# A change to a kernel

A Trainium2 kernel in raw Bass. Each change is traced through the code before it is run; then its result is given, and at the end why.

## The inputs

The reference program's inputs, by name, type and shape:

~~~text
x: float32 [4, 256, 256]
ctx_512: float32 [4, 256, 64]
L0_attn_Wq: float32 [256, 256]
L0_attn_bq: float32 [256]
L0_attn_Bq: float32 [16, 256]
L0_attn_Aq: float32 [256, 16]
L0_attn_Wk: float32 [256, 256]
L0_attn_bk: float32 [256]
L0_attn_Bk: float32 [16, 256]
L0_attn_Ak: float32 [256, 16]
L0_attn_Wv: float32 [256, 256]
L0_attn_bv: float32 [256]
L0_attn_Bv: float32 [16, 256]
L0_attn_Av: float32 [256, 16]
L0_attn_Wo: float32 [256, 256]
L0_attn_bo: float32 [256]
L0_attn_Bo: float32 [16, 256]
L0_attn_Ao: float32 [256, 16]
L0_xattn_Wq: float32 [2048, 256]
L0_xattn_w_kc_q: float32 [16, 128, 192]
L0_xattn_w_kc_kv: float32 [16, 128, 64]
L0_xattn_W_qr: float32 [16, 192, 64]
L0_xattn_W_kr: float32 [16, 64, 64]
L0_xattn_Wo: float32 [256, 2048]
L0_ffn_w_gate: float32 [1024, 256]
L0_ffn_w_up: float32 [1024, 256]
L0_ffn_w_down: float32 [256, 1024]
L0_ffn_ln_weight: float32 [1024]
L1_attn_qkv_w: float32 [768, 256]
L1_attn_qkv_b: float32 [768]
L1_attn_out_w: float32 [256, 256]
L1_attn_out_b: float32 [256]
L1_attn_alibi_slopes: float32 [16]
L1_ffn_gate_w: float32 [8, 256]
L1_ffn_w1: float32 [8, 128, 256]
L1_ffn_w2: float32 [8, 256, 128]
L1_ffn_w3: float32 [8, 128, 256]
L1_ffn_ws1: float32 [128, 256]
L1_ffn_ws2: float32 [256, 128]
L1_ffn_ws3: float32 [128, 256]
~~~

## The kernel

This version passes the check below. Parts that the changes do not touch are left out, as marked.

~~~python
from contextlib import ExitStack
import numpy as np
import concourse.bass as bass
from concourse import mybir
F32 = mybir.dt.float32
BF16 = mybir.dt.bfloat16
U32 = mybir.dt.uint32
ALU = mybir.AluOpType
ACT = mybir.ActivationFunctionType
AX = mybir.AxisListType
P = 128
BATCH, SEQ, DIM = 4, 256, 256
# ... lines 13 to 16 left out
QT = SEQ // P
# ... lines 18 to 27 left out
ITEMS = 8
TERMS = 6
SCOLS = 32
class Signal:
    def __init__(self, sem):
        self.sem = sem
        self.base = 0
    def at(self, n):
        return n + self.base
    def done(self, n):
        self.base += n
# ... lines 39 to 48 left out
def load_stage(c):
    nc, io = c.nc, c.io
    c.ps = c.ctx.enter_context(nc.psum_tensor("ps", [P, 8, BANK], F32))
# ... lines 52 to 55 left out
    c.qs = c.sbuf("qs", [P, ITEMS, 4, SEQ], BF16)
    c.ks = c.sbuf("ks", [P, ITEMS, 4, SEQ], BF16)
# ... lines 58 to 61 left out
    with nc.Block() as block:
# ... lines 63 to 67 left out
        def _(pool):
            for k, (tile, value) in enumerate(((c.qs[:, :, :, :].bitcast(F32), 0.0),
# ... lines 70 to 80 left out
def layer_norm(c, name, want_t=True):
    nc = c.nc
    with ExitStack() as st:
# ... lines 84 to 90 left out
        with nc.Block() as block:
# ... lines 92 to 112 left out
            def _(act):
                act.wait_ge(var_done.sem, var_done.at(1))
                act.activation(std[:, :], std[:, :], ACT.Sqrt).then_inc(std_done.sem, 1)
                if want_t:
                    for k in (0, 2):
                        act.wait_ge(tr_done.sem, tr_done.at(k + 1))
                        act.activation(c.xnT[:, k % 2, (k // 2) * BANK:(k // 2 + 1) * BANK],
                                       c.ps[:, k, :], ACT.Copy).then_inc(ev_done.sem, 1)
# ... lines 121 to 135 left out
        for s, n in ((stats_done, TT), (mv_done, TT), (var_done, 1), (std_done, 1), (rstd_done, 1),
                     (xn_done, TT), (tr_done, 4 if want_t else 0), (ev_done, 4 if want_t else 0)):
            s.done(n)
# ... lines 139 to 169 left out
def store_stack(sp, w, dst, parts, stored):
    for k, part in enumerate(((0, 0, 0, 1, 1, 2), (0, 1, 2, 0, 1, 0))[w]):
        sp.dma_start(dst[:, k], parts[:, part, :]).then_inc(stored.sem, 16)
def qkv_stage(c, st, name, wq, wk, wv, bias_io, scr_q, scr_k):
    nc, io = c.nc, c.io
    v = st.enter_context(nc.sbuf_tensor(f"{name}_v", [P, TT, DIM], F32))
    with ExitStack() as tmp:
# ... lines 177 to 183 left out
        vproj, v_done, stored = c.counter("qkv_vproj"), c.counter("qkv_v"), c.counter("qkv_stored")
        groups = [(w, ot, half) for w in range(2) for ot in range(DT) for half in range(HALF)]
        NG = len(groups)
        with nc.Block() as block:
            @block.sync
            def _(sp):
                sp.dma_start(bcol[:, :, :], io[bias_io + "_col"]).then_inc(bias_in.sem, 16)
                sp.dma_start(bv[:, :], io[bias_io][2:3, :].broadcast_to([P, DIM])).then_inc(bias_in.sem, 16)
                for k in range(2 * DT):
                    w, ot = divmod(k, DT)
                    sp.wait_ge(lo_done.sem, lo_done.at(HALF * (k + 1)))
                    store_stack(sp, w, (scr_q, scr_k)[w][8 * ot:8 * ot + 8], parts[:, w, ot, :, :],
                                stored)
                sp.wait_ge(stored.sem, stored.at(16 * TERMS * 2 * DT))
                sp.wait_ge(v_done.sem, v_done.at(TT // 2))
            @block.gpsimd
            def _(pool):
                for g, (w, ot, half) in enumerate(groups):
                    cols = slice(half * BANK, (half + 1) * BANK)
                    pool.wait_ge(mid_done.sem, mid_done.at(g + 1))
                    pool.tensor_tensor(parts[:, w, ot, 2, cols], rest[:, g % 2, :], parts[:, w, ot, 1, cols],
                                       ALU.subtract).then_inc(lo_done.sem, 1)
            @block.tensor
            def _(pe):
                for g, (w, ot, half) in enumerate(groups):
                    if g >= 4:
                        pe.wait_ge(rest_done.sem, rest_done.at(g - 3))
                    for dt in range(DT):
                        mm = pe.matmul(c.ps[:, g % 4, :], (wq, wk)[w][:, dt, ot * P:(ot + 1) * P],
                                       c.xnT[:, dt, half * BANK:(half + 1) * BANK],
                                       start=(dt == 0), stop=(dt == DT - 1))
                    mm.then_inc(proj.sem, 1)
                for t in range(TT):
                    for dt in range(DT):
                        mm = pe.matmul(c.ps[:, 4 + t // 2, (t % 2) * DIM:(t % 2 + 1) * DIM],
                                       c.xnT[:, dt, t * P:(t + 1) * P], wv[:, dt, :],
                                       start=(dt == 0), stop=(dt == DT - 1))
                    if t % 2:
                        mm.then_inc(vproj.sem, 1)
            @block.scalar
            def _(act):
                act.wait_ge(bias_in.sem, bias_in.at(32))
                for g, (w, ot, half) in enumerate(groups + [(None, None, None)]):
                    if g < NG:
                        act.wait_ge(proj.sem, proj.at(g + 1))
                        act.activation(parts[:, w, ot, 0, half * BANK:(half + 1) * BANK], c.ps[:, g % 4, :],
                                       ACT.Identity, bias=bcol[:, w, ot:ot + 1]).then_inc(hi_done.sem, 1)
                    if g >= 1:
                        w, ot, half = groups[g - 1]
                        act.wait_ge(rest_done.sem, rest_done.at(g))
                        act.activation(parts[:, w, ot, 1, half * BANK:(half + 1) * BANK],
                                       rest[:, (g - 1) % 2, :], ACT.Copy).then_inc(mid_done.sem, 1)
            @block.vector
            def _(dve):
                dve.wait_ge(bias_in.sem, bias_in.at(32))
                for g, (w, ot, half) in enumerate(groups):
                    dve.wait_ge(hi_done.sem, hi_done.at(g + 1))
                    if g >= 2:
                        dve.wait_ge(lo_done.sem, lo_done.at(g - 1))
                    dve.scalar_tensor_tensor(rest[:, g % 2, :], c.ps[:, g % 4, :], bcol[:, w, ot:ot + 1],
                                             parts[:, w, ot, 0, half * BANK:(half + 1) * BANK],
                                             ALU.add, ALU.subtract).then_inc(rest_done.sem, 1)
                for k in range(TT // 2):
                    dve.wait_ge(vproj.sem, vproj.at(k + 1))
                    dve.tensor_tensor(v[:, 2 * k:2 * k + 2, :],
                                      c.ps[:, 4 + k, :].rearrange("p (t o) -> p t o", t=2),
                                      bv[:, :].unsqueeze(1).broadcast_to([P, 2, DIM]), ALU.add)\
                        .then_inc(v_done.sem, 1)
        bias_in.done(32)
        for s in (proj, hi_done, rest_done, mid_done, lo_done):
            s.done(NG)
        vproj.done(TT // 2)
        v_done.done(TT // 2)
        stored.done(16 * TERMS * 2 * DT)
    return v
def attention_stage(c, name, hd, shared_k, scale, v, scr_q, scr_k, av_all, alibi=False):
    nc, io = c.nc, c.io
    rows = TERMS * hd
    s_rows = P - 2
    per_seq = 8 if shared_k else 4
# ... lines 264 to 272 stand in the diff
        qs = c.qs
        ks = c.ks[:, :, 0:NK, :]
        vs = sb("vs", [P, ITEMS, QT, NK, SCOLS])
        pt = sb("pt", [P, 2, QT, 4 * SEQ])
        one8 = sb("one8", [P, 4 * QT])
        nm = sb("nm", [P, ITEMS, 4 * QT])
        nms = sb("nms", [P, ITEMS, 2, 4 * QT], BF16)
        mT = sb("mT", [MAXR, ITEMS, P], BF16)
        if alibi:
            slope = sb("slope", [16, 2])
            wide = sb("wide", [16, 3, SEQ])
            pos = sb("pos", [16, SEQ])
            sl = sb("sl", [16, 9, SEQ], BF16)
            maskb = sb("maskb", [P, 3, BANK], BF16)
            maskf = sb("maskf", [P, 3, BANK])
        filled, fill_in = c.counter("at_filled"), c.counter("at_fill_in")
        al, al_in = c.counter("at_alibi"), c.counter("at_alibi_in")
        in_q = [c.counter(f"at_in{i}") for i in range(ITEMS)]
        m_in = [c.counter(f"at_m{i}") for i in range(ITEMS)]
        v_in = c.counter("at_v_in")
        s_done, mx_done = c.counter("at_s"), c.counter("at_mx")
        nh_done, nl_done = c.counter("at_nh"), c.counter("at_nl")
        tr_done, mt_done = c.counter("at_tr"), c.counter("at_mt")
        st_done, exp_done = c.counter("at_st"), c.counter("at_exp")
        av_done, out_done = c.counter("at_av"), c.counter("at_out")
        AL_STEPS = 10
# ... lines 299 to 304 stand in the diff
                if alibi:
                    sp.dma_start(slope[:, 0:1], io["slopes"]).then_inc(al_in.sem, 16)
                    sp.dma_start(pos[:, :], io["pos"].broadcast_to([16, SEQ])).then_inc(al_in.sem, 16)
                    sp.dma_start(maskf[:, :, :], io["masks"]).then_inc(al_in.sem, 16)
                    sp.wait_ge(al.sem, al.at(AL_STEPS))
                    sp.dma_start(c.scr_al.rearrange("k h q -> h k q"), sl[:, :, :]).then_inc(al_in.sem, 16)
                    sp.wait_ge(al_in.sem, al_in.at(64))
                    for i in range(0, ITEMS, per_seq):
                        slots = slice(i, i + per_seq)
                        for dst, first in ((qs, 0), (ks, 3)):
                            sp.dma_start(dst[rows:rows + 6, slots],
                                         c.scr_al[first:first + 6].rearrange("k (s h) q -> k s h q", s=per_seq))\
                                .then_inc(fill_in.sem, 16)
                with sp.Fori(0, N_ITER) as it:
                    for i in range(ITEMS):
                        n = it * ITEMS + i
                        toks = bass.ds(seq_of(it, i) * SEQ, SEQ)
                        hg = i % per_seq
                        sp.wait_ge(st_done.sem, st_done.at(2 * n + 2))
                        for dst, scr, heads in ((qs, scr_q, 4), (ks, scr_k, NK)):
                            sp.dma_start(dst[0:rows, i, :, :], scr[heads * hg:heads * (hg + 1), :, :, toks]
                                         .rearrange("h k d q -> (k d) h q")).then_inc(in_q[i].sem, 16)
            @block.gpsimd
            def _(pool):
                pool.memset(vs[:, :, :, :, :], 1.0).then_inc(filled.sem, 1)
                pool.memset(one8[:, :], 1.0).then_inc(filled.sem, 1)
                pool.wait_ge(filled.sem, filled.at(2))
                with pool.Fori(0, N_ITER) as it:
                    for i in range(ITEMS):
                        n = it * ITEMS + i
                        pool.wait_ge(av_done.sem, av_done.at(n + 1))
                        pool.wait_ge(filled.sem, filled.at(1))
                        hg = i % per_seq
                        pool.tensor_copy(vs[:, i, :, :, 0:hd],
                                         v[:, bass.ds(seq_of(it, i) * QT, QT), hg * NK * hd:(hg + 1) * NK * hd]
                                         .rearrange("p t (h d) -> p t h d", h=NK)).then_inc(v_in.sem, 1)
                        pool.wait_ge(mx_done.sem, mx_done.at(4 * n + 4))
                        pool.tensor_tensor(nms[:, i, 0, :], nm[:, i, :], one8[:, :], ALU.mult)\
                            .then_inc(nh_done.sem, 1)
                        pool.wait_ge(nh_done.sem, nh_done.at(n + 1))
                        pool.tensor_tensor(nms[:, i, 1, :], nm[:, i, :], nms[:, i, 0, :],
                                           ALU.subtract).then_inc(nl_done.sem, 1)
            @block.vector
            def _(dve):
                dve.sem_inc(st_done.sem, ST0)
                dve.sem_inc(av_done.sem, AV0)
                dve.sem_inc(out_done.sem, OUT0)
                if alibi:
                    dve.wait_ge(al_in.sem, al_in.at(48))
                    dve.tensor_copy(maskb[:, :, :], maskf[:, :, :]).then_inc(al.sem, 1)
                    dve.tensor_copy(sl[:, 3:6, :], pos[:, :].unsqueeze(1).broadcast_to([16, 3, SEQ]))\
                        .then_inc(al.sem, 1)
                    dve.tensor_scalar(slope[:, 1:2], slope[:, 0:1], 1.0 / scale, None, ALU.mult)\
                        .then_inc(al.sem, 1)
                    dve.wait_ge(al.sem, al.at(3))
                    dve.tensor_copy(wide[:, 0, :], slope[:, 1:2].broadcast_to([16, SEQ])).then_inc(al.sem, 1)
                    for k in range(3):
                        dve.wait_ge(al.sem, al.at(4 + 2 * k))
                        dve.tensor_copy(sl[:, k, :], wide[:, k, :]).then_inc(al.sem, 1)
                        if k < 2:
                            dve.wait_ge(al.sem, al.at(5 + 2 * k))
                            dve.tensor_tensor(wide[:, k + 1, :], wide[:, k, :], sl[:, k, :], ALU.subtract)\
                                .then_inc(al.sem, 1)
                    dve.wait_ge(al.sem, al.at(9))
                    dve.tensor_scalar(sl[:, 6:9, :], sl[:, 0:3, :], -1.0, None, ALU.mult).then_inc(al.sem, 1)
                def maxima(it, i):
                    for hh in range(4):
                        n = it * ITEMS + i
                        dve.wait_ge(s_done.sem, s_done.at(4 * n + hh + 1))
                        dve.tensor_reduce(nm[:, i, QT * hh:QT * hh + QT],
                                          c.ps[:, hh % 2, :].rearrange("p (t k) -> p t k", t=QT),
                                          AX.X, ALU.max, negate=True).then_inc(mx_done.sem, 1)
                def outputs(it, i):
                    n = it * ITEMS + i
# ... lines 379 to 423 stand in the diff
                                      start=True, stop=False)
                        for qt in range(QT):
                            mm = pe.matmul(c.ps[:, hh % 2, qt * SEQ:(qt + 1) * SEQ],
                                           qs[0:s_rows, i, hh, qt * P:(qt + 1) * P], ks[0:s_rows, i, kh, :],
                                           start=not alibi, stop=not alibi or qt == QT - 1)
# ... lines 429 to 445 stand in the diff
                                pe.matmul(c.ps[:, bank, :], c.identb[:, :], maskb[:, 1 + kt, :],
                                          start=True, stop=False)
                            if shared_k:
                                mm = pe.matmul(c.ps[:, bank, :], ks[:, i, 0, kt * P:(kt + 1) * P],
                                               qs[:, i, hh:hh + 2, :].rearrange("p h q -> p (h q)"),
                                               start=True, stop=True)
                            else:
                                for h in range(hh, hh + 2):
                                    mm = pe.matmul(c.ps[:, bank, (h % 2) * SEQ:(h % 2 + 1) * SEQ],
                                                   ks[:, i, h, kt * P:(kt + 1) * P], qs[:, i, h, :],
                                                   start=not alibi, stop=not alibi or h % 2 == 1)
                        mm.then_inc(st_done.sem, 1)
                def product(it, i):
                    n = it * ITEMS + i
# ... lines 460 to 466 stand in the diff
                                           pt[:, i % 2, kt, hh * SEQ:(hh + 1) * SEQ],
                                           start=(kt == 0), stop=(kt == QT - 1))
                    mm.then_inc(av_done.sem, 1)
# ... lines 470 to 488 stand in the diff
            fill_in.done(16 * N_FILL)
            al.done(AL_STEPS)
            al_in.done(64)
# ... lines 492 to 504 stand in the diff
    nc, io = c.nc, c.io
    heads = 4 * groups
    nb = groups * P // BANK
    with ExitStack() as tmp:
        def sb(n, shape, dt=F32):
            return tmp.enter_context(nc.sbuf_tensor(f"{name}_{n}", shape, dt))
        rec = sb("rec", [P, TT, heads])
        on = sb("on", [P, TT, heads, hd])
        onT = sb("onT", [P, DT, TOK])
        bo = sb("bo", [P, DIM])
        bias_in, tr_done, rec_done, on_done = (c.counter("no_bias"), c.counter("no_tr"), c.counter("no_rec"),
                                               c.counter("no_on"))
        t2_done, onT_done, y_done, x_done = (c.counter("no_t2"), c.counter("no_onT"), c.counter("no_y"),
                                             c.counter("no_x"))
        xb_done = c.counter("no_xb")
        def out_view(t):
            b0 = nb * (t % 2)
            return c.ps[:, b0:b0 + nb, :].rearrange("p b (h s) -> p (b h) s", s=SCOLS)
        with nc.Block() as block:
            @block.tensor
            def _(pe):
                def second(t):
                    pe.wait_ge(on_done.sem, on_done.at(t + 1))
                    if t >= 2:
                        pe.wait_ge(onT_done.sem, onT_done.at(t - 1))
                    for dt in range(DT):
                        mm = pe.transpose(c.ps[:, 4 + t % 2, dt * P:(dt + 1) * P],
                                          on[:, t, :, :].rearrange("p h d -> p (h d)")[:, dt * P:(dt + 1) * P],
                                          c.ident[:, :])
                    mm.then_inc(t2_done.sem, 1)
                def project(t):
                    pe.wait_ge(onT_done.sem, onT_done.at(t + 1))
                    if t >= 2:
                        pe.wait_ge(x_done.sem, x_done.at(t - 1))
                    for dt in range(DT):
                        mm = pe.matmul(c.ps[:, 6 + t % 2, 0:DIM], onT[:, dt, t * P:(t + 1) * P],
                                       wo[:, dt, :], start=(dt == 0), stop=(dt == DT - 1))
                    mm.then_inc(y_done.sem, 1)
                for t in range(TT + 2):
                    if t < TT:
                        if t >= 2:
                            pe.wait_ge(on_done.sem, on_done.at(t - 1))
                        for g in range(groups):
                            mm = pe.transpose(c.ps[:, nb * (t % 2) + g // 4, (g % 4) * P:(g % 4 + 1) * P],
                                              av_all[:, g, t * P:(t + 1) * P], c.ident[:, :])
                        mm.then_inc(tr_done.sem, 1)
                    if wo is not None and 1 <= t <= TT:
                        second(t - 1)
                    if wo is not None and t >= 2:
                        project(t - 2)
            @block.vector
            def _(dve):
                def residual(t):
                    dve.wait_ge(y_done.sem, y_done.at(t + 1))
                    dve.tensor_tensor(c.x[:, t, :], c.ps[:, 6 + t % 2, 0:DIM], c.x[:, t, :], ALU.add)\
                        .then_inc(x_done.sem, 1)
                if wo is not None:
                    dve.wait_ge(xb_done.sem, xb_done.at(1))
                for t in range(TT):
                    dve.wait_ge(tr_done.sem, tr_done.at(t + 1))
                    dve.reciprocal(rec[:, t, :], out_view(t)[:, :, hd:hd + 1].squeeze(2)).then_inc(rec_done.sem, 1)
                    dve.wait_ge(rec_done.sem, rec_done.at(t + 1))
                    dve.tensor_tensor(on[:, t, :, :], out_view(t)[:, :, 0:hd],
                                      rec[:, t, :].unsqueeze(2).broadcast_to([P, heads, hd]), ALU.mult)\
                        .then_inc(on_done.sem, 1)
                    if wo is None:
                        dve.wait_ge(on_done.sem, on_done.at(t + 1))
                        dve.tensor_tensor(c.x[:, t, :], on[:, t, :, :].rearrange("p h d -> p (h d)"),
                                          c.x[:, t, :], ALU.add).then_inc(x_done.sem, 1)
                    elif t >= 2:
                        residual(t - 2)
                if wo is not None:
                    residual(TT - 2)
                    residual(TT - 1)
            if wo is not None:
                @block.sync
                def _(sp):
                    sp.dma_start(bo[:, :], io[bias_io][3:4, :].broadcast_to([P, DIM])).then_inc(bias_in.sem, 16)
                @block.gpsimd
                def _(pool):
# ... lines 585 to 589 left out
                def _(act):
                    for t in range(TT):
                        act.wait_ge(t2_done.sem, t2_done.at(t + 1))
                        act.activation(onT[:, :, t * P:(t + 1) * P],
                                       c.ps[:, 4 + t % 2, 0:DIM].rearrange("p (t n) -> p t n", t=DT),
                                       ACT.Copy).then_inc(onT_done.sem, 1)
        for s in (tr_done, rec_done, on_done, x_done):
            s.done(TT)
        if wo is not None:
            for s in (t2_done, onT_done, y_done):
                s.done(TT)
            bias_in.done(16)
            xb_done.done(1)
PAIRS = 8
HK, DCQ, R = 128, 192, 64
def context_stage(c, st):
# ... lines 606 to 608 left out
    with ExitStack() as tmp:
# ... lines 610 to 613 left out
        tab = sb("tab", [P, 2, QT, CTX])
        t1 = sb("t1", [P, TT, CTX])
        loaded, step, tr = c.counter("mc_in"), c.counter("mc_step"), c.counter("mc_tr")
        half = CTX // 2
        with nc.Block() as block:
# ... lines 619 to 626 left out
            def _(dve):
                def by_seq(a):
                    return a.rearrange("p (b t) d -> p b (t d)", t=QT)
                def table(k):
                    return tab[:, k, :, :].rearrange("p t d -> p (t d)").unsqueeze(1)\
                        .broadcast_to([P, BATCH, QT * CTX])
                dve.memset(kvT[:, :], 0.0).then_inc(step.sem, 1)
                dve.wait_ge(loaded.sem, 64)
                dve.tensor_tensor(by_seq(t1[:, :, :]), by_seq(raw[:, :, :]), table(0), ALU.mult)\
                    .then_inc(step.sem, 1)
                dve.tensor_tensor(by_seq(rot[:, :, :]), by_seq(rot[:, :, :]), table(1), ALU.mult)\
                    .then_inc(step.sem, 1)
                dve.wait_ge(step.sem, 3)
                dve.tensor_tensor(kvr[:, :, :], t1[:, :, :], rot[:, :, :], ALU.add).then_inc(step.sem, 1)
                dve.wait_ge(tr.sem, 1)
                dve.tensor_copy(kvT[0:CTX, :], c.ps[0:CTX, 0:2, :].rearrange("p b n -> p (b n)"))\
                    .then_inc(step.sem, 1)
                dve.wait_ge(step.sem, 5)
            @block.tensor
            def _(pe):
                pe.wait_ge(step.sem, 4)
# ... lines 648 to 679 left out
def mla_pairs(c, st, kvr, kvT, ctxn, nw):
# ... lines 681 to 693 left out
    nm = sb("nm", [P, 2, BATCH, QT])
    MR = 2 * BATCH * QT
    mT = sb("mT", [MR, P])
    pt = sb("pt", [P, 2, 2, QT, SEQ])
# ... lines 698 to 705 left out
    q_ev, q_ev2, z_in, m_in = (c.counter("mp_q_ev"), c.counter("mp_q_ev2"), c.counter("mp_z_in"),
# ... lines 707 to 712 left out
    OUT0, CN0, Z0 = 1, 1, 1
# ... lines 714 to 721 left out
    with nc.Block() as block:
        @block.sync
        def _(sp):
# ... lines 725 to 739 left out
            with sp.Fori(1, PAIRS) as it:
# ... lines 741 to 760 left out
        def _(dve):
            dve.sem_inc(out.sem, OUT0)
            dve.sem_inc(cn.sem, CN0)
            dve.sem_inc(z_in.sem, Z0)
            dve.wait_ge(tab_in.sem, 16)
            dve.wait_ge(prep.sem, 6)
            with dve.Fori(0, PAIRS) as it:
# ... lines 768 to 782 left out
                for k in range(8):
                    dve.wait_ge(s_done.sem, it * 8 + (k + 1))
                    dve.tensor_reduce(nm[:, k % 2, k // 2, :],
                                      c.ps[:, k % 2, :].rearrange("p (t k) -> p t k", t=QT),
# ... lines 787 to 795 left out
                dve.wait_ge(out.sem, it * 8 + (OUT0 + 8))
# ... lines 797 to 800 left out
        def _(act):
            act.wait_ge(prep.sem, 6)
            with act.Fori(0, PAIRS) as it:
                for half in range(HALF):
                    act.wait_ge(kr.sem, it * 2 + (half + 1))
                    for h in range(2):
                        act.activation(ks[rows(h), h, half_cols(half)], c.ps[rows(h), 6 + half, :], ACT.Copy)\
                            .then_inc(k_ev.sem, 1)
                act.wait_ge(a_done.sem, it * 2 + 1)
                act.activation(mp[:, 0, :], c.ps[:, 0, 0:2 * DCQ], ACT.Copy).then_inc(mp_done.sem, 1)
                for half in range(HALF):
                    act.wait_ge(qr.sem, it * 2 + (half + 1))
                    act.activation(qa[rows(0), 0, half_cols(half)], c.ps[rows(0), 4 + half, :], ACT.Copy)\
                        .then_inc(q_ev.sem, 1)
                act.wait_ge(tr.sem, it + 1)
                act.activation(mT[:, :], c.ps[0:MR, 7, 0:P], ACT.Copy).then_inc(mt.sem, 1)
                act.wait_ge(mt.sem, it + 1)
                for h in range(2):
                    act.dma_start(qa[m_row(h), h, :], mT[h * MR // 2:(h + 1) * MR // 2, :]).then_inc(m_in.sem, 16)
                for b in range(BATCH):
# ... lines 821 to 823 left out
                    act.activation(pt[:, b % 2, :, :, :].rearrange("p h t q -> p (h t q)"),
                                   c.ps[:, 2 + 2 * (b % 2):4 + 2 * (b % 2), :].rearrange("p b n -> p (b n)"),
                                   ACT.Exp).then_inc(ex.sem, 1)
                act.wait_ge(out.sem, it * 8 + (OUT0 + 8))
                act.activation(lns[:, :], sm[:, :], ACT.Ln).then_inc(ln_done.sem, 1)
                act.wait_ge(ln_done.sem, it + 1)
                act.activation(sm[:, :], lns[:, :], ACT.Exp, scale=-1.0).then_inc(inv_done.sem, 1)
        @block.tensor
        def _(pe):
            pe.wait_ge(prep.sem, 6)
            with pe.Fori(0, PAIRS) as it:
                pe.wait_ge(w_k.sem, it * 16 + 16)
                pe.wait_ge(out.sem, it * 8 + OUT0)
# ... lines 837 to 881 left out
                for k in range(8):
# ... lines 883 to 888 left out
                    for qt in range(QT):
# ... lines 890 to 900 left out
                pe.wait_ge(m_in.sem, it * 32 + 32)
                def scores_t(b):
                    if b == 1:
                        pe.wait_ge(nw_done.sem, it + 1)
                    if b >= 2:
                        pe.wait_ge(ex.sem, it * 4 + (b - 1))
                    for h in range(2):
                        bank = 2 + 2 * (b % 2) + h
                        queries = slice(b * SEQ, (b + 1) * SEQ)
                        for kt in range(QT):
                            keys = ks[:, h, b * SEQ + kt * P:b * SEQ + (kt + 1) * P]
                            dst = c.ps[:, bank, kt * SEQ:(kt + 1) * SEQ]
                            mm = pe.matmul(dst, keys, qa[:, h, queries], start=True, stop=True)
                    mm.then_inc(stt.sem, 1)
                def product(b):
                    pe.wait_ge(ex.sem, it * 4 + (b + 1))
                    pe.wait_ge(out.sem, it * 8 + (OUT0 + 2 * b))
                    for cols, lhs in ((slice(0, SEQ), None), (slice(SEQ, 2 * SEQ), ones)):
                        for kt in range(QT):
                            for h in range(2):
                                w = kvr[:, b * QT + kt, :] if lhs is None else ones[:, :]
                                mm = pe.matmul(c.ps[rows(h), 6, cols], w, pt[:, b % 2, h, kt, :],
                                               start=(kt == 0), stop=(kt == QT - 1))
                    mm.then_inc(av.sem, 1)
                scores_t(0)
                for b in range(1, BATCH):
                    scores_t(b)
                    product(b - 1)
                product(BATCH - 1)
FT = FFN // P
def ternary_weights(c, st):
# ... lines 932 to 934 left out
    with ExitStack() as tmp:
# ... lines 936 to 941 left out
        summed, total, step, q = c.counter("fw_sum"), c.counter("fw_total"), c.counter("fw_step"), c.counter("fw_q")
        with nc.Block() as block:
# ... lines 944 to 956 left out
            def _(pe):
                pe.wait_ge(step.sem, 1)
# ... lines 959 to 962 left out
            def _(dve):
                dve.memset(ones[:, :], 1.0).then_inc(step.sem, 1)
                dve.wait_ge(total.sem, 1)
                dve.tensor_scalar(mean[:, :], c.ps[:, 0, 0:3], 1.0 / (FFN * DIM), QUANT_EPS, ALU.mult, ALU.max)\
                    .then_inc(step.sem, 1)
                dve.wait_ge(step.sem, 2)
                dve.reciprocal(inv[:, :], mean[:, :]).then_inc(step.sem, 1)
                dve.wait_ge(step.sem, 3)
# ... lines 971 to 982 left out
def quantise(dve, tile, scale, out, sig, first, n):
    dve.tensor_scalar(tile, tile, scale, INT8_MAX, ALU.mult, ALU.min).then_inc(sig.sem, 1)
# ... lines 985 to 988 left out
def ffn_stages(c):
    nc, io = c.nc, c.io
    with ExitStack() as st:
# ... lines 992 to 1007 left out
        with nc.Block() as block:
# ... lines 1009 to 1050 left out
            def _(act):
                act.wait_ge(tr.sem, 1)
                for dt in range(DT):
                    act.activation(xqT[:, dt, :], bank16(dt), ACT.Copy).then_inc(ev.sem, 1)
                for t in range(TT):
# ... lines 1056 to 1059 left out
                    act.activation(sg[:, t % 2, :], c.ps[:, b:b + 2, :].rearrange("p b n -> p (b n)"),
                                   ACT.Silu, scale=deq[:, 0, t:t + 1]).then_inc(silu.sem, 1)
        with ExitStack() as tmp:
# ... lines 1063 to 1075 left out
            with nc.Block() as block:
# ... lines 1077 to 1080 left out
                def _(act):
# ... lines 1082 to 1088 left out
                    for t in range(TT):
# ... lines 1090 to 1092 left out
                        act.activation(hqT[:, t % 2, :, :].rearrange("p f n -> p (f n)"), bank16(t % 2), ACT.Copy)\
# ... lines 1094 to 1178 left out
def split_context(c, v):
    nc, io = c.nc, c.io
    with ExitStack() as tmp:
# ... lines 1182 to 1190 left out
        with nc.Block() as block:
# ... lines 1192 to 1201 left out
            def _(pool):
                for k, (tile, first) in enumerate(((c.qs[:, :, :, :], 0), (c.ks[:, :, 0:1, :], 0),
                                                   (c.qs[:, :, :, :], 96), (c.ks[:, :, 0:1, :], 96))):
# ... lines 1205 to 1215 left out
            def _(act):
                for dt in range(DT):
                    act.activation(qp[:, dt, 0, :], c.xnT[:, dt, :], ACT.Copy).then_inc(qh.sem, 1)
                act.wait_ge(tr.sem, 1)
                act.activation(kp[:, 0, :], kps, ACT.Copy).then_inc(k_s.sem, 1)
                for dt in range(DT):
                    act.wait_ge(q_r.sem, dt + 1)
                    act.activation(qp[:, dt, 1, :], qrest[:, dt, :], ACT.Copy).then_inc(q_m.sem, 1)
                act.wait_ge(k_s.sem, 2)
                act.activation(kp[:, 1, :], krest[:, :], ACT.Copy).then_inc(k_s.sem, 1)
# ... lines 1226 to 1239 left out
def moe_stages(c):
# ... lines 1241 to 1243 left out
    with ExitStack() as st:
# ... lines 1245 to 1258 left out
        with nc.Block() as block:
# ... lines 1260 to 1280 left out
            def _(act):
# ... lines 1282 to 1285 left out
                act.activation(gT[:, :], c.ps[0:NX, 1:3, :].rearrange("p b n -> p (b n)"), ACT.Copy)\
# ... lines 1287 to 1323 left out
        with nc.Block() as block:
            @block.sync
            def _(sp):
                with sp.Fori(0, NX // BUF) as it:
# ... lines 1328 to 1335 left out
            def _(dve):
                dve.sem_inc(down.sem, D0)
                with dve.Fori(0, NX // BUF) as it:
# ... lines 1339 to 1357 left out
            def _(act):
                with act.Fori(0, NX // BUF) as it:
# ... lines 1360 to 1364 left out
            def _(pool):
                with pool.Fori(0, NX // BUF) as it:
# ... lines 1367 to 1375 left out
            def _(pe):
# ... lines 1377 to 1402 left out
                with pe.Fori(0, NX // BUF) as it:
# ... lines 1404 to 1444 left out
def _constants():
    q = np.arange(SEQ)
    causal = np.where(q[None, :] <= q[:, None], 0.0, NEG).astype(np.float32)
    masks = np.stack([
        causal.reshape(QT, P, SEQ).transpose(1, 0, 2).reshape(P, BANK),
# ... lines 1450 to 1464 left out
    rope_k = np.stack([t.reshape(QT, P, CTX) for t in (cos_k, sin_signed)])
# ... lines 1466 to 1527 left out
~~~

## The check

Each version is built for the chip and then run in the instruction-level simulator with its race detector on. The run must end, and the outputs must be finite and agree with the reference within bounds. A version can fail by a data race, a semaphore race, a deadlock, NaN or inf, wrong values, a read of memory that it has not written, or a refusal by the build. The simulator fills memory that was never written with NaN and refuses most reads of bytes that still belong to an earlier tile. The race detector takes semaphore waits and drains, with what follows from them, as order. Queue order serves between TensorE's matmuls and transposes, except in the row-tile case below; on another engine it does not order a compute instruction's write after an earlier compute instruction's read, whatever the distance. It also counts as data races, when nothing orders them, two engines on one PSUM bank and 32-partition quadrant, reads included; two matmuls from different row tiles of one tiling mode into one bank and quadrant; and two Pool instructions in which different Q7 cores both read or both write the same 16 partitions, the cores being counted from each operand's start partition. A wait on an engine's compute instruction covers its earlier compute instructions. Most reads of SBUF or PSUM bytes last written under another tensor's name are refused, padding included.

## Change 1, to the kernel above

~~~diff
--- before.py
+++ after.py
@@ -264,9 +264,9 @@
     n_seq = ITEMS // per_seq
     NK = 1 if shared_k else 4
     N_ITER = BATCH // n_seq
-    LAG = 2
+    LAG, TLAG = 3, 2
     MAXR = 4 * QT * 2
-    ST0, AV0, OUT0 = 2 * ITEMS, ITEMS, 1
+    ST0, AV0, OUT0, EX0 = 2 * ITEMS, ITEMS, 1, 2
     with ExitStack() as st:
         def sb(n, shape, dt=F32):
             return st.enter_context(nc.sbuf_tensor(f"{name}_{n}", shape, dt))
@@ -299,6 +299,15 @@
         N_FILL = 2 * ITEMS // per_seq
         def seq_of(it, i):
             return it * n_seq + i // per_seq
+        def ahead(step, it, i, last):
+            if i < ITEMS:
+                step(it, i)
+            elif not last:
+                step(it + 1, i - ITEMS)
+        def iterations(engine, body):
+            with engine.Fori(0, N_ITER - 1) as it:
+                body(it, False)
+            body(N_ITER - 1, True)
         with nc.Block() as block:
             @block.sync
             def _(sp):
@@ -379,45 +388,48 @@
                     dve.wait_ge(av_done.sem, av_done.at(AV0 + n + 1))
                     dve.tensor_scalar(av_all[:, i % per_seq, bass.ds(seq_of(it, i) * SEQ, SEQ)],
                                       c.ps[:, 6, 0:SEQ], 1.0, None, ALU.mult).then_inc(out_done.sem, 1)
-                with dve.Fori(0, N_ITER) as it:
-                    for i in range(LAG):
-                        maxima(it, i)
-                    for i in range(ITEMS + 1):
-                        if i + LAG < ITEMS:
-                            maxima(it, i + LAG)
-                        if i >= 1:
-                            outputs(it, i - 1)
+                def body(it, last):
+                    for i in range(ITEMS):
+                        ahead(maxima, it, i + LAG, last)
+                        outputs(it, i)
+                dve.sem_inc(exp_done.sem, EX0)
+                for i in range(LAG):
+                    maxima(0, i)
+                iterations(dve, body)
             @block.scalar
             def _(act):
                 def max_rows(it, i):
                     n = it * ITEMS + i
                     act.wait_ge(tr_done.sem, tr_done.at(n + 1))
-                    act.activation(mT[:, i, :], c.ps[0:MAXR, 7, 0:P], ACT.Copy).then_inc(mt_done.sem, 1)
+                    act.activation(mT[:, i, :], c.ps[0:MAXR, 7, (i % 2) * P:(i % 2 + 1) * P], ACT.Copy)\
+                        .then_inc(mt_done.sem, 1)
                     act.wait_ge(mt_done.sem, mt_done.at(n + 1))
-                    for part in range(2):
-                        act.dma_start(qs[s_rows + part:s_rows + part + 1, i, :, :],
-                                      mT[4 * QT * part:4 * QT * (part + 1), i, :])\
-                            .then_inc(m_in[i].sem, 16)
-                with act.Fori(0, N_ITER) as it:
-                    max_rows(it, 0)
+                    act.dma_start(qs[s_rows:P, i, :, :], mT[:, i, :]).then_inc(m_in[i].sem, 16)
+                def exponentials(it, i):
+                    n = it * ITEMS + i
+                    act.wait_ge(av_done.sem, av_done.at(AV0 + n - 1))
+                    for kt in range(QT):
+                        act.wait_ge(st_done.sem, st_done.at(ST0 + 2 * n + kt + 1))
+                        act.activation(pt[:, i % 2, kt, :],
+                                       c.ps[:, 2 + 2 * kt:4 + 2 * kt, :].rearrange("p b n -> p (b n)"),
+                                       ACT.Exp, scale=scale).then_inc(exp_done.sem, 1)
+                def body(it, last):
                     for i in range(ITEMS):
-                        n = it * ITEMS + i
-                        if i + 1 < ITEMS:
-                            max_rows(it, i + 1)
-                        act.wait_ge(av_done.sem, av_done.at(AV0 + n - 1))
-                        for kt in range(QT):
-                            act.wait_ge(st_done.sem, st_done.at(ST0 + 2 * n + kt + 1))
-                            act.activation(pt[:, i % 2, kt, :],
-                                           c.ps[:, 2 + 2 * kt:4 + 2 * kt, :].rearrange("p b n -> p (b n)"),
-                                           ACT.Exp, scale=scale).then_inc(exp_done.sem, 1)
+                        ahead(max_rows, it, i + TLAG, last)
+                        exponentials(it, i)
+                for i in range(TLAG):
+                    max_rows(0, i)
+                iterations(act, body)
             @block.tensor
             def _(pe):
+                def is_first(it, i):
+                    return isinstance(it, int) and it == 0 and i == 0
                 def scores(it, i):
                     n = it * ITEMS + i
                     pe.wait_ge(in_q[i].sem, in_q[i].at((it + 1) * 32))
                     for hh in range(4):
                         kh = 0 if shared_k else hh
-                        if i > 0 or hh > 1:
+                        if not is_first(it, i) or hh > 1:
                             pe.wait_ge(mx_done.sem, mx_done.at(4 * n + hh - 1))
                         if alibi:
                             pe.matmul(c.ps[:, hh % 2, :], c.identb[:, :], maskb[:, 0, :],
@@ -429,17 +441,16 @@
                         mm.then_inc(s_done.sem, 1)
                 def max_transpose(it, i):
                     n = it * ITEMS + i
-                    if i > 0:
-                        pe.wait_ge(mt_done.sem, mt_done.at(n))
+                    if not is_first(it, i - 1) and not is_first(it, i):
+                        pe.wait_ge(mt_done.sem, mt_done.at(n - 1))
                     pe.wait_ge(nl_done.sem, nl_done.at(n + 1))
-                    pe.matmul(c.ps[0:MAXR, 7, 0:P], nms[:, i, :, :].rearrange("p a b -> p (a b)"),
+                    pe.matmul(c.ps[0:MAXR, 7, (i % 2) * P:(i % 2 + 1) * P], nms[:, i, :, :].rearrange("p a b -> p (a b)"),
                               c.identb[:, :], start=True, stop=True).then_inc(tr_done.sem, 1)
                 def scores_t(it, i):
                     n = it * ITEMS + i
-                    pe.wait_ge(m_in[i].sem, m_in[i].at((it + 1) * 32))
+                    pe.wait_ge(m_in[i].sem, m_in[i].at((it + 1) * 16))
                     for kt in range(QT):
-                        if i > 0:
-                            pe.wait_ge(exp_done.sem, exp_done.at(2 * n - 1 + kt))
+                        pe.wait_ge(exp_done.sem, exp_done.at(EX0 + 2 * n - 1 + kt))
                         for hh in range(0, 4, 2):
                             bank = 2 + 2 * kt + hh // 2
                             if alibi:
@@ -460,7 +471,7 @@
                     pe.wait_ge(v_in.sem, v_in.at(n + 1))
                     pe.wait_ge(out_done.sem, out_done.at(OUT0 + n))
                     for kt in range(QT):
-                        pe.wait_ge(exp_done.sem, exp_done.at(2 * n + kt + 1))
+                        pe.wait_ge(exp_done.sem, exp_done.at(EX0 + 2 * n + kt + 1))
                         for hh in range(4):
                             mm = pe.matmul(c.ps[SCOLS * hh:SCOLS * (hh + 1), 6, 0:SEQ],
                                            vs[:, i, kt, 0 if shared_k else hh, :],
@@ -470,19 +481,18 @@
                 if alibi:
                     pe.wait_ge(fill_in.sem, fill_in.at(16 * N_FILL))
                     pe.wait_ge(al.sem, al.at(1))
-                with pe.Fori(0, N_ITER) as it:
-                    for i in range(LAG):
-                        scores(it, i)
-                    max_transpose(it, 0)
-                    for i in range(ITEMS + 1):
-                        if i + LAG < ITEMS:
-                            scores(it, i + LAG)
-                        if i >= 1:
-                            product(it, i - 1)
-                        if i + 1 < ITEMS:
-                            max_transpose(it, i + 1)
-                        if i < ITEMS:
-                            scores_t(it, i)
+                for i in range(LAG):
+                    scores(0, i)
+                for i in range(TLAG):
+                    max_transpose(0, i)
+                scores_t(0, 0)
+                def body(it, last):
+                    for i in range(ITEMS):
+                        ahead(scores, it, i + LAG, last)
+                        ahead(max_transpose, it, i + TLAG, last)
+                        ahead(scores_t, it, i + 1, last)
+                        product(it, i)
+                iterations(pe, body)
         n_items = N_ITER * ITEMS
         filled.done(2)
         if alibi:
@@ -492,13 +502,13 @@
         for s in in_q:
             s.done(32 * N_ITER)
         for s in m_in:
-            s.done(32 * N_ITER)
+            s.done(16 * N_ITER)
         for s in (v_in, nh_done, nl_done, tr_done, mt_done):
             s.done(n_items)
         s_done.done(4 * n_items)
         mx_done.done(4 * n_items)
         st_done.done(ST0 + 2 * n_items)
-        exp_done.done(2 * n_items)
+        exp_done.done(EX0 + 2 * n_items)
         av_done.done(AV0 + n_items)
         out_done.done(OUT0 + n_items)
 def normalise_stage(c, st, name, groups, hd, av_all, wo, bias_io):
~~~

### Trace

1. Hunks in order.
 - Constants: `LAG, TLAG = 3, 2`; `EX0 = 2` is added.
 - `ahead` and `iterations`: a Fori over `N_ITER - 1` trips, then an unrolled last body.
 - Vector: `sem_inc(exp_done, EX0)`, three `maxima` up front, then `maxima(i+3)`, `outputs(i)`.
 - Scalar: `max_rows` reads half `i % 2` of bank 7, and one DMA replaces two; two `max_rows` come up front, then `max_rows(i+2)`, `exponentials(i)`.
 - Tensor: `is_first`; the waits on mx, mt, m_in and exp shift; bank 7 is written in halves; the order becomes scores(0..2), transposes 0 and 1, scores_t(0), then scores(i+3), transpose(i+2), scores_t(i+1), product(i).
 - Counter totals: `m_in` 16 per trip, `exp_done` plus EX0.

2. Trip counts. With `per_seq` 8, `n_seq` is 1 and N_ITER is 4; with `per_seq` 4 they are 2 and 2. The Fori therefore runs 3 or 1 trips. In the Fori `it + 1` reaches at most N_ITER - 1, and `last` suppresses the overrun, so every item gets each step once. The sync and Pool loops keep N_ITER trips, so their counts match.

3. exp_done. Does the seed race with the Scalar increments? scores_t(0,0) waits for 2 + 0 - 1 + kt, which is 1 and 2, and only the Vector seed can supply these. Scalar's first exponential waits `st_done.at(ST0 + 1)`, which follows that wait. For n = 5, kt = 1 the wait is 2 + 10 = 12, exactly the count after exp(4): 2 + 2*5. Product n waits EX0 + 2n + kt + 1, which is 2n + 4 at kt = 1, the count after exp(n). The total `EX0 + 2 * n_items` agrees.

4. scores on banks 0 and 1. For n = 0, hh 0 and 1 skip the wait, and hh = 2 waits for mx 1. For n = 1, hh = 0 the wait is 3, that is, the reduction of hh = 2 of item 0, which used the same bank 0. In the Fori, items 3 to 7 wait anyway. The bank reuse is covered.

5. Slot reuse over trips. Item 8 uses slot 0. The sync DMA waits `st_done.at(18)`, which is 16 + 2, hence scores_t(0); scores(0) precedes that on the Tensor queue. PE asks for `in_q[0]` at 64 when i = 5, after scores_t(5), so no cycle forms. Pool's item 8 waits av 9, product(0), done well before transpose(8) at i = 6. `nm` slot 0 is rewritten after s_done of item 8, which PE issues after transpose(0), which waited `nl_done` 1. `nms` slot 0 is rewritten after product(0), behind transpose(0). `mT` slot 0 and the `qs` rows 126 and 127 are rewritten after tr_done 9, behind scores_t(0), which waited `m_in[0]`.

6. The merged DMA. The destination `qs[s_rows:P, i, :, :]` is [2, 4, 256], 2048 elements; the source `mT[:, i, :]` is [16, 128], 2048 elements. Row 8*part + r lands at offset 128*r of partition 126 + part, the same mapping as before. The old copies already paired [1, 4, 256] with [8, 128], so unequal shapes as such were accepted. Each side steps partitions in dim 0 as written. The one DMA adds 16, matching `(it + 1) * 16` and `16 * N_ITER`.

7. Banks 2 to 5 and `pt`. scores_t(n) waits for exp(n-1) of the same kt, so the two banks of that kt are free. exp(n) waits `AV0 + n - 1`, product n - 2, which used the same `pt` half. Bank 6 is guarded by `OUT0 + n`.

8. Deadlock. PE's first body runs scores(3), whose waits need maxima(2) and its own earlier reductions; Vector has both next. transpose(2) needs Pool item 2, which needs maxima(2). Scalar's max_rows(2) precedes exp(0), and PE issues transpose(2) before product(0). The remaining steps line up likewise; no cycle appears.

9. Bank 7. Do the two halves make PE and Scalar independent? Both halves, `(i % 2) * P` of 128 fp32, lie in the first 1 KiB of one 2 KiB bank, on partitions 0 to 15, so quadrant 0. The Trainium skill on PSUM says that different addresses in one bank and quadrant still collide, and asks for guarding by bank and quadrant. So transpose(n) must be ordered after the Scalar read of item n - 1, not only of n - 2.

10. Steady trip: transpose(i+2) for i >= 1. Its own wait, `mt_done.at(n - 1)`, covers only the read of item i. But PE has passed product(i-1), which waited for the last exponential of item i - 1. Scalar issues max_rows(i+1) before exponentials(i-1), and a wait on a compute instruction covers its engine's earlier compute instructions. So the read of item i + 1 is ordered there, and the reverse direction follows from `tr_done`.

11. First trips. PE issues transpose(0), then transpose(1). For i = 1, `is_first(it, i - 1)` is is_first(0, 0), true, so the `mt_done` wait is skipped. The only wait is `nl_done.at(2)`. That comes from Pool item 1, which waits mx 8 from Vector, which waits s_done 8 from PE; Pool's `av_done` wait is met by the seed. None passes through Scalar. Meanwhile max_rows(0,0) starts at `tr_done.at(1)`, met by transpose(0) alone, and reads bank 7, partitions 0 to 15. transpose(1)'s write of columns 128 to 255 in the same bank and quadrant is unordered with that read in both directions.

12. Same gap once more: transpose(2) at i = 0 waits `mt_done.at(1)`, which covers the read of item 0. scores_t(0) waited `m_in[0]`, again item 0, and no product has yet run. The read in max_rows(0,1) is thus unordered with transpose(2), which also overwrites half 0 of that bank.

13. Weighing. Slot reuse, counts and the wait cycle close. The two unordered pairs on bank 7 exist on every schedule, in the prologue of each attention call, and precede any output. The forecast is a data race in the form of a PSUM bank conflict between `max_transpose(0, 1)` and the Scalar copy in `max_rows(0, 0)`.

Verdict before the run: it fails with a data race (chance of passing: 6 in 100).

### Result

The version failed with a data race.

~~~text
PsumBankConflict: PSUM bank conflict (core 0): Activation READ(ps) and the earlier PE WRITE(ps) both use PSUM bank 7, partitions 0-31, and nothing orders them: the earlier instruction is PE instruction #82 and engine Activation is only synchronized with PE instructions through #81.
Prior Instruction I-1057 :  PE Matmult wait:S[at_nl]>=2 out=[dt.float32@ps_set+3712:[[4096, 16], [1, 128]]] in=[dt.bfloat16@identb_set:[[128, 128], [1, 128]], dt.bfloat16@a0_nms_set+16:[[128, 128], [1, 16]]] start_tensor_calc=True stop_tensor_calc=True tile_size=(128, 32) tile_position=(0, 0)  update:S[at_tr]++1
Current Instruction I-865 : ACT Activation wait:S[at_tr]>=1 out=[dt.bfloat16@a0_mT_set:[[1024, 16], [1, 128]]] in=[dt.float32@ps_set+3584:[[4096, 16], [1, 128]], 0, 1, 0] func=ActivationFunctionType.Copy  update:S[at_mt]++1
~~~

## Trying a fix

Step 11 found it: PE #82, `wait:S[at_nl]>=2`, is `max_transpose(0, 1)`; the Activation waiting `at_tr>=1` is the copy in `max_rows(0, 0)`. Step 12's pair shares the slip. The wait must count item n - 1's read: `mt_done.at(n)`, skipped for item 0 only.

~~~diff
--- before.py
+++ after.py
@@ -442,6 +442,6 @@
                 def max_transpose(it, i):
                     n = it * ITEMS + i
-                    if not is_first(it, i - 1) and not is_first(it, i):
-                        pe.wait_ge(mt_done.sem, mt_done.at(n - 1))
+                    if not is_first(it, i):
+                        pe.wait_ge(mt_done.sem, mt_done.at(n))
                     pe.wait_ge(nl_done.sem, nl_done.at(n + 1))
                     pe.matmul(c.ps[0:MAXR, 7, (i % 2) * P:(i % 2 + 1) * P], nms[:, i, :, :].rearrange("p a b -> p (a b)"),
~~~

Each transpose after item 0 now follows the Scalar read of the item before it, and `tr_done` orders the other direction. No cycle should form: `max_rows(i + 1)` stands before `exponentials(i - 1)`, which `product(i - 1)` already required, and the prologue's copies need only earlier transposes. No counter total changes. The remaining risk is a fault hidden so far, in the merged DMA or the loop crossing; both recount cleanly, so a pass is likely. Chance of passing: 87 in 100.

The patched version passed the check.

The pass confirms that the one wait closes the reported race and leaves no fault that the check finds; the patched version was not run on a chip. It cures the fault. It takes away only an overlap that the bank rule forbids, that of a transpose with the previous item's copy, so the halves `(i % 2) * P` in one bank cannot buy it. `max_transpose(0, 2)` uses the same mended line, and no run tested that pair alone.

## Why change 1 failed

Bank and quadrant decide, not the address: the rule comes from the check and from the Trainium skill on PSUM. Before the change, `if i > 0` with `mt_done.at(n)` ordered each transpose after the previous copy within a trip. At i = 0 of a later trip, the last product's wait on the exponentials covered it.

On a chip (not run) an overlap would raise `PSUM_COLLISION`, status 1004, and the copy could read wrong values, by the Trainium skill on PSUM.

The trace in hindsight. The forecast was right, and steps 9 and 11 decide the case: the rule and the exact pair. Step 13 places both pairs in the prologue, while `max_transpose(0, 2)` is issued at i = 0 of the first loop trip, as step 12 has it.

Step 10's steady trip holds: product i - 1 waits on exponentials that Scalar issues after `max_rows` of item i + 1.

Step 12's second pair, `max_transpose(0, 2)` against `max_rows(0, 1)`, was not reported by the failing run. The code supports it: that transpose waits only for `mt_done.at(1)`. In the patched version the wait is `mt_done.at(2)`, so the pair is ordered.

The patched version keeps the `exp_done` seed, the merged DMA and the loop order, so the doubts of steps 3, 6 and 8 are settled for the simulator.

To carry over. When a change double-buffers a PSUM tile and relaxes the wait by one item, check that the two halves lie in different banks or quadrants; if not, the write of one half must still be ordered against the other engine's read of the other half. Check this in the prologue and first trips apart from the steady loop, where another wait may supply the order.
